# A change to a kernel

A Trainium2 kernel in raw Bass. Each change is traced through the code before it is run; then its result is given, and at the end why.

## The inputs

The reference program's inputs, by name, type and shape:

~~~text
x: float32 [16, 112, 112, 96]
L0_conv_qkv_w: float32 [96, 288]
L0_conv_qkv_b: float32 [288]
L0_conv_proj_w: float32 [96, 96]
L0_conv_proj_b: float32 [96]
L0_conv_rel_bias: float32 [169, 3]
L0_conv_ln1_g: float32 [96]
L0_conv_ln1_b: float32 [96]
L0_conv_ln2_g: float32 [96]
L0_conv_ln2_b: float32 [96]
L0_conv_fc1_w: float32 [96, 384]
L0_conv_fc1_b: float32 [384]
L0_conv_fc2_w: float32 [384, 96]
L0_conv_fc2_b: float32 [96]
L1_conv_dw_kernel: float32 [3, 3, 1, 96]
L1_conv_dw_bias: float32 [96]
L1_conv_pw_kernel: float32 [1, 1, 96, 96]
L1_conv_pw_bias: float32 [96]
L1_conv_gamma: float32 [96]
L1_conv_beta: float32 [96]
L1_conv_moving_mean: float32 [96]
L1_conv_moving_var: float32 [96]
~~~

## The kernel

This version passes the check below.

~~~python
from contextlib import ExitStack
import numpy as np
import concourse.bass as bass
from concourse import mybir
ALU = mybir.AluOpType
ACT = mybir.ActivationFunctionType
F32 = mybir.dt.float32
AX_X = mybir.AxisListType.X
WS, SHIFT = 7, 3
NT = WS * WS
HW, C, HEADS = 112, 96, 3
HD = C // HEADS
NWIN = HW // WS
TOK = WS * HW
PT_ = WS * NWIN
HALF = TOK // 2
HID = 4 * C
MC = HID // 128
PAIRS = NWIN // 2
GROUPS = [(0, 3), (3, 3), (6, 2)]
HEAD_ORDER = ((0, 1, 2), (2, 0, 1))
HALVES = ((0, 4), (4, 3))
SCALE = float(HD) ** -0.5
LN_EPS, BN_EPS = 1e-4, 1e-3
MASKED = -100.0
MAP_W = HW + 2
AREA = 10
AREAS = 5
TOP_ROWS, LOW_ROWS = 5, 2
ACT_NORM = 4
LOOP_FIRST = 6
KEYS = 4 * 16
UNROLL = 4
def swin_conv_kernel(nc, x, qkv_w, qkv_b, proj_w, proj_b, rel_bias_rt, ln1_g, ln1_b, ln2_g, ln2_b,
                     fc1_w, fc1_b, fc2_w, fc2_b, dw_kernel, dw_bias, pw_kernel, pw_bias, gamma, beta,
                     moving_mean, moving_var, eye, rolled_eye, mask, head_blocks, out):
    B = x.shape[0]
    NS = B * NWIN
    LOOPS = (NS - 3 - LOOP_FIRST) // UNROLL
    x_chunks = x.rearrange("b h (c j) f -> (b h c) (j f)", j=WS)
    out_rows = out.rearrange("b h w f -> (b h) w f")
    def nth(strip, tiles, tile):
        if isinstance(strip, int) and strip > NS - 1:
            return tiles * NS
        return tiles * strip + tile + 1
    def wait(eng, sem, count):
        if isinstance(count, int) and count <= 0:
            return
        eng.wait_ge(sem, count)
    def has(strip):
        return not isinstance(strip, int) or 0 <= strip < NS
    def start(value, most):
        if isinstance(value, int):
            return value
        return nc.s_assert_within(value, 0, most,
                                  skip_runtime_bounds_check_because="it follows from the strip's number")
    def steps(eng, step, first=-2):
        for t in range(first, LOOP_FIRST):
            step(t, t % UNROLL)
        with eng.Fori(0, LOOPS) as it:
            for u in range(UNROLL):
                step(it * UNROLL + (LOOP_FIRST + u), (LOOP_FIRST + u) % UNROLL)
        for t in range(LOOP_FIRST + UNROLL * LOOPS, NS + 4):
            step(t, t % UNROLL)
    def is_zero(value, period):
        return 1 - (value + period - 1) // period
    def area_of_strip(s):
        k = s % NWIN
        own = k % 2 + (k + 1) // NWIN + is_zero(s % (2 * NWIN), 2 * NWIN) * 3 \
            + is_zero((s + NWIN) % (2 * NWIN), 2 * NWIN) * 4
        return own * AREA
    def area_below_strip(s):
        k = (s + 1) % NWIN
        below = k % 2 + (k + 1) // NWIN + is_zero((s + 1) % (2 * NWIN), 2 * NWIN) * 4 \
            + is_zero((s + 1 + NWIN) % (2 * NWIN), 2 * NWIN) * 3
        return below * AREA
    with ExitStack() as ctx:
        def sb(name, *shape):
            return ctx.enter_context(nc.sbuf_tensor(name, list(shape), F32))
        def sem(name):
            return ctx.enter_context(nc.semaphore(name))
        ident = sb("ident", 128, 128)
        roll = sb("roll", PT_, PT_)
        heads = sb("heads", 128, 4, C)
        table = sb("table", 128, 2, PAIRS * HEADS, NT)
        wqkv = sb("wqkv", C, 2 * C + 4 * HD)
        wproj = sb("wproj", C + 1, C)
        w1 = sb("w1", C, HID)
        w2 = sb("w2", 128, MC, C)
        wpw = sb("wpw", C + 1, C)
        taps = sb("taps", C, 9)
        cols = sb("cols", C, 8)
        bqkv = sb("bqkv", C, 3)
        bfc1 = sb("bfc1", 128, MC)
        minus_half = sb("minus_half", 128, WS)
        x_in = sb("x_in", PT_, 4, WS, C)
        xn = sb("xn", PT_, WS, C)
        x1 = sb("x1", PT_, WS, C)
        x1n = sb("x1n", PT_, WS, C)
        o_tile = sb("o_tile", HW, 2, WS, C)
        xT = sb("xT", C, NWIN, 64)
        qT = sb("qT", C, TOK + 16)
        kT = sb("kT", C, TOK)
        kbd = sb("kbd", C, HEADS + 1, TOK)
        prob = sb("prob", 128, PAIRS * HEADS, 64)
        vbd = sb("vbd", 128, 2, NWIN * C)
        probT = sb("probT", 128, 4, 3, 128)
        attnT = sb("attnT", C + 1, NT, NWIN)
        x1T = sb("x1T", C, TOK)
        hT = sb("hT", 128, MC, TOK)
        acc = sb("acc", C + 1, 2, WS, HW)
        ymap = sb("ymap", C, AREAS * AREA, MAP_W)
        smax = sb("smax", 128, PAIRS * HEADS)
        ssum = sb("ssum", 128, PAIRS * HEADS)
        srec = sb("srec", 128, PAIRS * HEADS)
        ln = [{name: sb(f"{name}{i}", PT_, *shape) for name, shape in
               (("stats", (WS, 6)), ("sum", (WS,)), ("diff", (WS,)), ("dev", (WS,)), ("between", (WS,)),
                ("within", (WS,)), ("minus_mean", (WS,)), ("var_eps", (WS,)), ("rstd", (WS,)),
                ("offset", (WS,)))} for i in (1, 2)]
        bank = [ctx.enter_context(nc.psum_tensor(f"bank{i}", [128, 512], F32)) for i in range(8)]
        const_loaded, rows_loaded = sem("const_loaded"), sem("rows_loaded")
        bias_loaded, bias_doubled, row_moved = sem("bias_loaded"), sem("bias_doubled"), sem("row_moved")
        pool_cleared, dve_set, pe_set, pool_set = sem("pool_cleared"), sem("dve_set"), sem("pe_set"), sem("pool_set")
        x_loaded = [sem(f"x_loaded{i}") for i in range(4)]
        out_stored = [sem(f"out_stored{i}") for i in range(2)]
        k_ready = sem("k_ready")
        xt_psum, q_psum, k_psum, v_psum = sem("xt_psum"), sem("q_psum"), sem("k_psum"), sem("v_psum")
        s_psum, pt_psum, o_psum, proj_psum = sem("s_psum"), sem("pt_psum"), sem("o_psum"), sem("proj_psum")
        x1t_psum, h_psum, y_psum, yt_psum = sem("x1t_psum"), sem("h_psum"), sem("y_psum"), sem("yt_psum")
        pw_psum = sem("pw_psum")
        xt_ready, q_ready, k_copied, exp_done = sem("xt_ready"), sem("q_ready"), sem("k_copied"), sem("exp_done")
        pt_ready, o_ready, x1t_ready = sem("pt_ready"), sem("o_ready"), sem("x1t_ready")
        h_ready, ymap_ready, out_ready = sem("h_ready"), sem("ymap_ready"), sem("out_ready")
        xn_ready, x1n_ready = sem("xn_ready"), sem("x1n_ready")
        s_biased, max_ready, sum_done, rec_ready = sem("s_biased"), sem("max_ready"), sem("sum_done"), sem("rec_ready")
        v_ready, y_ready, x1_ready = sem("v_ready"), sem("y_ready"), sem("x1_ready")
        stats_done = [sem("stats1_done"), sem("stats2_done")]
        parts_done = [sem("parts1_done"), sem("parts2_done")]
        halves_done = [sem("halves1_done"), sem("halves2_done")]
        ln_ready = [sem("ln1_ready"), sem("ln2_ready")]
        top_done, low_done = sem("top_done"), sem("low_done")
        shifted, p_ready = sem("shifted"), sem("p_ready")
        rstd_done = [sem("rstd1_done"), sem("rstd2_done")]
        scale_ready = [sem("scale1_ready"), sem("scale2_ready")]
        xn_rest, x1n_rest = sem("xn_rest"), sem("x1n_rest")
        bias0 = hT[:, 0, 0:HEADS * NT]
        maskt = hT[:, 1, 0:4 * NT].rearrange("p (a b m) -> p a b m", a=2, b=2)
        pw_raw = hT[0:C, 2, 0:C]
        qkv_raw = hT[0:C, 2, C:4 * C]
        proj_row = hT[0:1, 2, 4 * C:5 * C]
        w1_raw = x1T[:, 0:HID]
        rows = x1[0:1].rearrange("p j f -> p (j f)")
        proj_b_row, pw_b_row, gamma_row, beta_row, mean_row, var_row, one_row = (
            rows[:, i * C:(i + 1) * C] for i in range(7))
        scratch = x1n[0:1].rearrange("p j f -> p (j f)")
        inv_row, var_eps, row_a, row_b, pw_row, std_row, mh_row = (scratch[:, i * C:(i + 1) * C] for i in range(7))
        block = ctx.enter_context(nc.Block())
        @block.sync
        def _(sp):
            const = [
                (ident[:], eye), (roll[:], rolled_eye), (heads[:], head_blocks), (maskt, mask),
                (qkv_raw, qkv_w), (wproj[0:C], proj_w), (w1_raw, fc1_w),
                (w2[:], fc2_w.rearrange("(m p) n -> p m n", p=128)),
                (pw_raw, pw_kernel.rearrange("a b i o -> (a b i) o")),
                (taps[:], dw_kernel),
                (bqkv[:], qkv_b),
                (bfc1[:], fc1_b),
            ] + [(cols[:, i:i + 1], v.rearrange("(f u) -> f u", u=1))
                 for i, v in enumerate((ln1_g, ln1_b, ln2_g, ln2_b, fc2_b, dw_bias))]
            for dst, src in const:
                sp.dma_start(dst, src).then_inc(const_loaded, 16)
            for dst, src in ((proj_b_row, proj_b), (pw_b_row, pw_bias), (gamma_row, gamma), (beta_row, beta),
                             (mean_row, moving_mean), (var_row, moving_var)):
                sp.dma_start(dst, src.rearrange("(u f) -> u f", u=1)).then_inc(rows_loaded, 16)
            def load(t, phase):
                s = t + 3
                if not has(s):
                    return
                slot = (phase + 3) % UNROLL
                wait(sp, x1_ready, nth(t - 1, 2, 1))
                image, k = s // NWIN, s % NWIN
                first = (image * HW + k * WS + SHIFT) * NWIN
                wrapped = (image * HW + (k + 1) % NWIN * WS) * NWIN
                top = (WS - SHIFT) * NWIN
                dst = x_in[:, slot].rearrange("p j f -> p (j f)")
                sp.dma_start(dst[0:top], x_chunks[bass.ds(start(first, B * HW * NWIN - top), top)]).then_inc(x_loaded[slot], 16)
                sp.dma_start(dst[top:PT_], x_chunks[bass.ds(start(wrapped, B * HW * NWIN - (PT_ - top)), PT_ - top)]).then_inc(x_loaded[slot], 16)
            def spread_keys(t):
                if not has(t + 1):
                    return
                wait(sp, s_psum, nth(t, 3, 2))
                wait(sp, k_copied, nth(t + 1, 2, 1))
                for h, part in ((0, 1), (1, 2), (2, 0), (2, 3)):
                    hp = slice(h * HD, (h + 1) * HD)
                    sp.dma_start(kbd[hp, part, :], kT[hp, :]).then_inc(k_ready, 16)
            def store(t, phase):
                i = t - 4
                if not has(i):
                    return
                slot = phase % 2
                wait(sp, out_ready, nth(i, 2, 1))
                image, k = i // NWIN, (i + 1) % NWIN
                top = image * HW + k * WS + 2
                low = image * HW + (k + 1) % NWIN * WS
                for row, at, n in ((top, 0, TOP_ROWS), (low, TOP_ROWS, LOW_ROWS)):
                    sp.dma_start(out_rows[bass.ds(start(row, B * HW - n), n)].rearrange("r w f -> w r f"),
                                 o_tile[:, slot, at:at + n]).then_inc(out_stored[slot], 16)
            def step(t, phase):
                load(t, phase)
                spread_keys(t)
                store(t, phase)
            sp.wait_ge(pool_cleared, 1)
            side = 2 * WS - 1
            for jx in range(WS):
                for ry in range(WS):
                    n = jx * WS + ry
                    src = rel_bias_rt[:, WS - 1 - jx:side - jx, WS - 1 - ry:side - ry]
                    sp.dma_start(bias0[n:n + 1], src).then_inc(bias_loaded, 16)
            load(-3, 1)
            sp.wait_ge(bias_loaded, 16 * NT)
            sp.dma_start(bias0[64:64 + NT], bias0[0:NT]).then_inc(bias_doubled, 16)
            sp.wait_ge(dve_set, 6)
            sp.dma_start(wproj[C:C + 1], proj_row).then_inc(row_moved, 16)
            sp.wait_ge(dve_set, 12)
            sp.dma_start(wpw[C:C + 1], pw_row).then_inc(row_moved, 16)
            sp.wait_ge(pool_cleared, 2)
            steps(sp, step)
            stores = [(NS + 1) // 2, NS // 2]
            sp.wait_ge(out_stored[1], 32 * stores[0])
            sp.wait_ge(out_stored[0], 32 * stores[1])
        @block.tensor
        def _(pe):
            pe.wait_ge(const_loaded, 16 * 18)
            pe.wait_ge(rows_loaded, 16 * 6)
            for i in range(3):
                pe.matmul(bank[0][0:C, i:i + 1], qkv_raw[:, i * C:(i + 1) * C], cols[:, 1:2], start=True, stop=True)
            for m in range(MC):
                pe.matmul(bank[1][:, m:m + 1], w1_raw[:, m * 128:(m + 1) * 128], cols[:, 3:4], start=True, stop=True)
            pe.matmul(bank[2][0:1, 0:C], cols[:, 5:6], pw_raw, start=True, stop=True).then_inc(pe_set, 1)
            pe.wait_ge(dve_set, 3)
            pe.matmul(bank[3][0:1, 0:C], bqkv[:, 2:3], wproj[0:C], start=True, stop=True).then_inc(pe_set, 1)
            pe.wait_ge(dve_set, 9)
            pe.matmul(bank[4][0:C, 0:C], one_row, inv_row, start=True, stop=True).then_inc(pe_set, 1)
            pe.wait_ge(dve_set, 14)
            pe.wait_ge(row_moved, 32)
            pe.wait_ge(pool_cleared, 2)
            def scores(t):
                if not has(t):
                    return
                wait(pe, q_ready, nth(t, 2, 1))
                wait(pe, k_ready, KEYS * nth(t, 1, 0))
                for g, (first, n) in enumerate(GROUPS):
                    if g == 0:
                        wait(pe, xt_ready, nth(t + 1, 2, 1))
                    elif g == 1:
                        wait(pe, y_ready, nth(t - 2, 2, 1))
                    else:
                        wait(pe, ymap_ready, nth(t - 2, 2, 1))
                    for p in range(n):
                        for side in range(2):
                            w = 2 * (first + p) + side
                            mm = pe.matmul(bank[g][64 * side:64 * side + 64, p * HEADS * NT:(p + 1) * HEADS * NT],
                                           qT[:, w * NT:w * NT + 64],
                                           kbd[:, 1 - (first + p) % 2:4 - (first + p) % 2, w * NT:(w + 1) * NT],
                                           start=True, stop=True)
                    mm.then_inc(s_psum, 1)
            def queries_keys(t):
                if not has(t + 1):
                    return
                wait(pe, xt_ready, nth(t + 1, 2, 1))
                for u in range(2):
                    if u == 0:
                        wait(pe, pt_ready, nth(t - 1, 4, 1))
                    else:
                        wait(pe, ymap_ready, nth(t - 2, 2, 0))
                    pe.matmul(bank[3 + u][0:C, 0:HALF], wqkv[:, 0:C], xT[:, 8 * u:8 * u + 8, 0:NT],
                              start=True, stop=True).then_inc(q_psum, 1)
                for u in range(2):
                    if u == 0:
                        wait(pe, x1_ready, nth(t - 1, 2, 0))
                    else:
                        wait(pe, o_ready, nth(t - 1, 2, 1))
                    pe.matmul(bank[5 + u][0:C, 0:HALF], wqkv[:, C:2 * C], xT[:, 8 * u:8 * u + 8, 0:NT],
                              start=True, stop=True).then_inc(k_psum, 1)
            def values(t, tiles):
                if not has(t + 1):
                    return
                for i in tiles:
                    wait(pe, s_biased, nth(t, 3, i + 1))
                    for j in range(8):
                        for side in range(2):
                            rhs = wqkv[:, 2 * C + side * 2 * HD:2 * C + (side + 1) * 2 * HD]
                            mm = pe.matmul(bank[1 + i][64 * side:64 * side + 64, j * 2 * HD:(j + 1) * 2 * HD],
                                           xT[:, 8 * i + j], rhs, start=True, stop=True)
                    mm.then_inc(v_psum, 1)
            def turn_x1(t):
                if not has(t - 1):
                    return
                wait(pe, x1n_ready, nth(t - 1, 1, 0))
                wait(pe, x1n_rest, nth(t - 1, 1, 0))
                for i, (js, b) in enumerate(((range(0, 4), 7), (range(4, 7), 0))):
                    if i == 0:
                        wait(pe, x1_ready, nth(t - 1, 2, 1))
                    else:
                        wait(pe, s_biased, nth(t, 3, 0))
                    for a, j in enumerate(js):
                        mm = pe.transpose(bank[b][0:C, a * PT_:(a + 1) * PT_], x1n[:, j, :], ident[0:PT_, 0:PT_])
                    mm.then_inc(x1t_psum, 1)
            def hidden(t, half):
                if not has(t - 1):
                    return
                for i in range(MC * half, MC * (half + 1)):
                    m = i % MC
                    first, n = ((0, 4), (4, 3))[half]
                    if m == 0:
                        wait(pe, x1t_ready, nth(t - 1, 2, half))
                    if i < 2:
                        wait(pe, k_copied, nth(t + 1, 2, i))
                    elif i == 2:
                        wait(pe, x1t_ready, nth(t - 1, 2, 0))
                    else:
                        wait(pe, h_ready, nth(t - 1, 6, i - 3))
                    pe.matmul(bank[5 + i % 3][:, 0:n * PT_], w1[:, m * 128:(m + 1) * 128],
                              x1T[:, first * PT_:(first + n) * PT_], start=True, stop=True).then_inc(h_psum, 1)
            def second_layer(t):
                if not has(t - 1):
                    return
                for half, (first, n) in enumerate(((0, 4), (4, 3))):
                    wait(pe, h_ready, nth(t - 1, 6, 3 * half + 2))
                    if half == 0:
                        wait(pe, x1t_ready, nth(t - 1, 2, 1))
                    else:
                        wait(pe, v_ready, nth(t + 1, 2, 0))
                    for a in range(n):
                        j = first + a
                        for m in range(MC):
                            mm = pe.matmul(bank[half][0:PT_, a * C:(a + 1) * C], hT[:, m, j * PT_:(j + 1) * PT_],
                                           w2[:, m, :], start=(m == 0), stop=(m == MC - 1))
                    mm.then_inc(y_psum, 1)
            def turn_probs(t, d):
                wait(pe, p_ready, nth(t, 3, (2 * d + 1) // 3))
                if d == 0:
                    wait(pe, v_ready, nth(t + 1, 2, 1))
                elif d < 3:
                    wait(pe, q_ready, nth(t + 1, 2, d - 1))
                    wait(pe, out_ready, nth(t - 4, 2, d - 1))
                else:
                    wait(pe, pt_ready, nth(t, 4, 0))
                b = bank[(2, 3, 4, 2)[d]]
                for i, slot in enumerate((0, 4, 2)):
                    mm = pe.transpose(b[:, i * 128:(i + 1) * 128], prob[:, 6 * d + slot:6 * d + slot + 2, :], ident[:])
                mm.then_inc(pt_psum, 1)
            def weigh_values(t, phase, d):
                if d == 0:
                    wait(pe, v_ready, nth(t, 2, 1))
                    wait(pe, h_ready, nth(t - 1, 6, 3))
                if d == 2:
                    wait(pe, h_ready, nth(t - 1, 6, 4))
                wait(pe, pt_ready, nth(t, 4, d))
                b, v = bank[5 + d // 2], vbd[:, phase % 2]
                for j in range(4):
                    w = 4 * d + j
                    at = (w % 8) * NT
                    side = 64 * (j % 2)
                    for h in range(HEADS):
                        mm = pe.matmul(b[h * HD:(h + 1) * HD, at:at + NT], v[:, w * C + h * HD:w * C + (h + 1) * HD],
                                       probT[:, d, j // 2 if h < 2 else 2, side:side + NT], start=True, stop=True)
                if d % 2:
                    mm.then_inc(o_psum, 1)
            def attend(t, phase):
                if not has(t):
                    return
                turn_probs(t, 0)
                turn_probs(t, 1)
                turn_probs(t, 2)
                weigh_values(t, phase, 0)
                turn_probs(t, 3)
                for d in range(1, 4):
                    weigh_values(t, phase, d)
            def turn_x(t):
                if not has(t + 2):
                    return
                wait(pe, xn_ready, nth(t + 2, 1, 0))
                wait(pe, xn_rest, nth(t + 2, 1, 0))
                for i, (js, perm, b) in enumerate(((range(3, 7), ident[0:PT_, 0:PT_], 7),
                                                   (range(0, 3), roll[:], 0))):
                    if i == 0:
                        wait(pe, h_ready, nth(t - 1, 6, 5))
                    else:
                        wait(pe, y_ready, nth(t - 1, 2, 0))
                    for a, j in enumerate(js):
                        mm = pe.transpose(bank[b][0:C, a * PT_:(a + 1) * PT_], xn[:, j, :], perm)
                    mm.then_inc(xt_psum, 1)
            def pointwise(t, phase):
                if not has(t - 4):
                    return
                wait(pe, top_done, nth(t - 4, 9, 8))
                wait(pe, low_done, nth(t - 4, 9, 8))
                for i, ((first, n), b) in enumerate(zip(HALVES, (3, 4))):
                    wait(pe, q_ready, nth(t + 1, 2, i))
                    wait(pe, ymap_ready, nth(t - 2, 2, 1))
                    wait(pe, out_ready, nth(t - 5, 2, i))
                    for a in range(n):
                        mm = pe.matmul(bank[b][0:HW, a * C:(a + 1) * C], acc[:, phase % 2, first + a, :], wpw[:],
                                       start=True, stop=True)
                    mm.then_inc(pw_psum, 1)
            def turn_y(t):
                if not has(t - 1):
                    return
                for i, (first, n, b) in enumerate(((0, 4, 4), (4, 3, 2))):
                    wait(pe, y_ready, nth(t - 1, 2, i))
                    wait(pe, pt_ready, nth(t, 4, i + 2))
                    for a in range(n):
                        mm = pe.transpose(bank[b][0:C, a * PT_:(a + 1) * PT_], x1[:, first + a, :],
                                          ident[0:PT_, 0:PT_])
                    mm.then_inc(yt_psum, 1)
            def project(t):
                if not has(t):
                    return
                wait(pe, o_ready, nth(t, 2, 1))
                for i, (first, n, b) in enumerate(((0, 4, 5), (4, 3, 7))):
                    if i == 1:
                        wait(pe, xt_ready, nth(t + 2, 2, 0))
                    for a in range(n):
                        j = first + a
                        col = j - SHIFT if j >= SHIFT else j - SHIFT + WS
                        mm = pe.matmul(bank[b][0:PT_, a * C:(a + 1) * C],
                                       attnT[:, col * WS:(col + 1) * WS, :], wproj[:],
                                       start=True, stop=True)
                    mm.then_inc(proj_psum, 1)
            def step(t, phase):
                scores(t)
                queries_keys(t)
                values(t, (0,))
                turn_x1(t)
                values(t, (1,))
                hidden(t, 0)
                pointwise(t, phase)
                hidden(t, 1)
                second_layer(t)
                attend(t, phase)
                turn_x(t)
                turn_y(t)
                project(t)
            steps(pe, step)
        @block.scalar
        def _(act):
            act.wait_ge(dve_set, 14)
            act.wait_ge(pool_cleared, 2)
            def exps(t, g):
                if not has(t):
                    return
                first, n = GROUPS[g]
                wait(act, shifted, nth(t, 3, g))
                p = prob[:, HEADS * first:HEADS * (first + n), 0:NT]
                act.activation(p, p, ACT.Exp).then_inc(exp_done, 1)
            def queries(t):
                if not has(t + 1):
                    return
                wait(act, s_psum, nth(t, 3, 2))
                for u in range(2):
                    wait(act, q_psum, nth(t + 1, 2, u))
                    act.activation(qT[:, u * HALF:(u + 1) * HALF], bank[3 + u][0:C, 0:HALF], ACT.Identity,
                                   bias=bqkv[:, 0:1], scale=SCALE).then_inc(q_ready, 1)
            def keys(t):
                if not has(t + 1):
                    return
                wait(act, k_ready, KEYS * nth(t, 1, 0))
                for u in range(2):
                    wait(act, k_psum, nth(t + 1, 2, u))
                    act.activation(kT[:, u * HALF:(u + 1) * HALF], bank[5 + u][0:C, 0:HALF], ACT.Identity,
                                   bias=bqkv[:, 1:2]).then_inc(k_copied, 1)
            def outputs(t, phase):
                if not has(t - 4):
                    return
                slot = phase % 2
                wait(act, out_stored[slot], 32 * ((t - 4) // 2))
                for i, ((first, n), b) in enumerate(zip(HALVES, (3, 4))):
                    wait(act, pw_psum, nth(t - 4, 2, i))
                    act.copy(o_tile[:, slot, first:first + n],
                             bank[b][0:HW, 0:n * C].rearrange("p (r f) -> p r f", r=n)).then_inc(out_ready, 1)
            def normalise(which, s, dst, src, ready):
                b = ln[which]
                wait(act, scale_ready[which], nth(s, 1, 0))
                for j in range(ACT_NORM):
                    last = act.activation(dst[:, j], src[:, j], ACT.Identity, bias=b["offset"][:, j:j + 1],
                                          scale=b["rstd"][:, j:j + 1])
                last.then_inc(ready, 1)
            def x1_turned(t):
                if not has(t - 1):
                    return
                wait(act, h_psum, nth(t - 2, 6, 5))
                for i, (first, n, b) in enumerate(((0, 4, 7), (4, 3, 0))):
                    wait(act, x1t_psum, nth(t - 1, 2, i))
                    act.copy(x1T[:, first * PT_:(first + n) * PT_], bank[b][0:C, 0:n * PT_]).then_inc(x1t_ready, 1)
            def gelus(t, half):
                if not has(t - 1):
                    return
                wait(act, y_psum, nth(t - 2, 2, 1))
                for i in range(MC * half, MC * (half + 1)):
                    m = i % MC
                    first, n = ((0, 4), (4, 3))[half]
                    wait(act, h_psum, nth(t - 1, 6, i))
                    act.activation(hT[:, m, first * PT_:(first + n) * PT_], bank[5 + i % 3][:, 0:n * PT_],
                                   ACT.Gelu_apprx_tanh, bias=bfc1[:, m:m + 1]).then_inc(h_ready, 1)
            def probs_turned(t):
                if not has(t):
                    return
                wait(act, o_psum, nth(t - 1, 2, 1))
                for d in range(4):
                    wait(act, pt_psum, nth(t, 4, d))
                    act.copy(probT[:, d].rearrange("p i n -> p (i n)"), bank[(2, 3, 4, 2)[d]][:, 0:384])\
                        .then_inc(pt_ready, 1)
            def attention_out(t):
                if not has(t):
                    return
                wait(act, proj_psum, nth(t - 1, 2, 1))
                far = (WS - SHIFT) * WS
                for u in range(2):
                    wait(act, o_psum, nth(t, 2, u))
                    src = bank[5 + u][0:C, 0:8 * NT].rearrange("p (w n) -> p w n", w=8)
                    dst = attnT[0:C].rearrange("p n w -> p w n")
                    act.copy(dst[:, 8 * u:8 * u + 8, 0:far], src[:, :, 0:far])
                    inner = 8 - u
                    last = act.copy(dst[:, 8 * u + 1:8 * u + 1 + inner, far:], src[:, 0:inner, far:])
                    if u == 1:
                        last = act.copy(dst[:, 0, far:], src[:, 7, far:])
                    last.then_inc(o_ready, 1)
            def x_turned(t):
                if not has(t + 2):
                    return
                wait(act, v_psum, nth(t + 1, 2, 1))
                for i, (first, n, b) in enumerate(((0, 4, 7), (4, 3, 0))):
                    wait(act, xt_psum, nth(t + 2, 2, i))
                    src = bank[b][0:C, 0:n * PT_].rearrange("p (n w) -> p n w", w=NWIN)
                    dst = xT[:].rearrange("p w n -> p n w")[:, first * WS:(first + n) * WS, :]
                    act.copy(dst, src).then_inc(xt_ready, 1)
            def into_map(t, phase):
                if not has(t - 1):
                    return
                s = t - 1
                wait(act, top_done, nth(t - 3, 9, 8))
                wait(act, low_done, nth(t - 3, 9, 8))
                area = area_of_strip(s)
                if phase == 0:
                    parts = [(0, 4, area + 2), (4, 3, area + 6 + (s % NWIN + 1) // NWIN)]
                else:
                    parts = [(0, 7, area + 2)]
                parts.append((5, 2, area_below_strip(s)))
                for i, ((first, n), b) in enumerate(zip(HALVES, (4, 2))):
                    wait(act, yt_psum, nth(s, 2, i))
                    src = bank[b][0:C, 0:n * PT_].rearrange("p (j r c) -> p j r c", j=n, r=WS)
                    for r0, nr, row in parts:
                        dst = ymap[:, bass.ds(start(row, AREAS * AREA - nr), nr), 1:1 + HW].rearrange("p r (c j) -> p j r c", j=WS)
                        last = act.activation(dst[:, first:first + n], src[:, :, r0:r0 + nr, :], ACT.Relu,
                                              bias=cols[:, 4:5])
                    last.then_inc(ymap_ready, 1)
            def step(t, phase):
                queries(t)
                if has(t - 1):
                    wait(act, x1t_psum, nth(t - 2, 2, 1))
                    normalise(1, t - 1, x1n, x1, x1n_ready)
                keys(t)
                x1_turned(t)
                for g in range(3):
                    exps(t, g)
                gelus(t, 0)
                outputs(t, phase)
                gelus(t, 1)
                if has(t + 2):
                    wait(act, xt_psum, nth(t + 1, 2, 1))
                    normalise(0, t + 2, xn, x_in[:, (phase + 2) % UNROLL], xn_ready)
                probs_turned(t)
                attention_out(t)
                x_turned(t)
                into_map(t, phase)
            steps(act, step)
        @block.vector
        def _(dve):
            dve.memset(attnT[C:C + 1], 1.0)
            dve.memset(acc[C:C + 1], 1.0)
            dve.memset(one_row, 1.0).then_inc(dve_set, 1)
            dve.wait_ge(const_loaded, 16 * 18)
            dve.wait_ge(rows_loaded, 16 * 6)
            dve.wait_ge(pe_set, 1)
            dve.tensor_tensor(bfc1[:], bank[1][:, 0:MC], bfc1[:], ALU.add).then_inc(dve_set, 1)
            dve.tensor_tensor(bqkv[:], bank[0][0:C, 0:3], bqkv[:], ALU.add).then_inc(dve_set, 1)
            dve.wait_ge(dve_set, 3)
            dve.tensor_scalar(bqkv[:, 0:1], bqkv[:, 0:1], SCALE, None, ALU.mult).then_inc(dve_set, 1)
            dve.tensor_scalar(wqkv[:, 0:2 * C], qkv_raw[:, 0:2 * C], cols[:, 0:1], None, ALU.mult)
            raw_heads = qkv_raw[:, 2 * C:3 * C].rearrange("p (h f) -> p h f", h=HEADS)
            v_heads = wqkv[:, 2 * C:].rearrange("p (h f) -> p h f", h=4)
            dve.tensor_scalar(v_heads[:, 0:2], raw_heads[:, 0:3:2], cols[:, 0:1], None, ALU.mult)
            dve.tensor_scalar(v_heads[:, 2:4], raw_heads[:, 1:3], cols[:, 0:1], None, ALU.mult)\
                .then_inc(dve_set, 1)
            dve.wait_ge(pe_set, 2)
            dve.tensor_tensor(proj_row, bank[3][0:1, 0:C], proj_b_row, ALU.add).then_inc(dve_set, 1)
            dve.tensor_scalar(w1[:], w1_raw, cols[:, 2:3], None, ALU.mult).then_inc(dve_set, 1)
            dve.tensor_scalar(var_eps, var_row, BN_EPS, None, ALU.add).then_inc(dve_set, 1)
            dve.wait_ge(pool_set, 1)
            dve.tensor_tensor(inv_row, std_row, gamma_row, ALU.mult).then_inc(dve_set, 1)
            dve.tensor_tensor(row_a, bank[2][0:1, 0:C], pw_b_row, ALU.add).then_inc(dve_set, 1)
            dve.wait_ge(dve_set, 10)
            dve.tensor_tensor(row_b, row_a, mean_row, ALU.subtract).then_inc(dve_set, 1)
            dve.wait_ge(dve_set, 11)
            dve.tensor_tensor(row_a, row_b, inv_row, ALU.mult).then_inc(row_step := sem("row_step"), 1)
            dve.wait_ge(row_step, 1)
            dve.tensor_tensor(pw_row, row_a, beta_row, ALU.add).then_inc(dve_set, 1)
            dve.wait_ge(pe_set, 3)
            dve.tensor_tensor(wpw[0:C], bank[4][0:C, 0:C], pw_raw, ALU.mult).then_inc(dve_set, 1)
            dve.wait_ge(bias_doubled, 16)
            for last_strip in range(2):
                for p in range(PAIRS):
                    m = maskt[:, last_strip, p // (PAIRS - 1)]
                    for i, h in enumerate(HEAD_ORDER[p % 2]):
                        last = dve.tensor_tensor(table[:, last_strip, HEADS * p + i], bias0[:, h * NT:(h + 1) * NT],
                                                 m, ALU.add)
            last.then_inc(dve_set, 1)
            dve.wait_ge(dve_set, 14)
            dve.wait_ge(pool_cleared, 2)
            dve.wait_ge(row_moved, 32)
            def add_bias(t, phase, g):
                if not has(t):
                    return
                first, n = GROUPS[g]
                if g == 0:
                    wait(dve, pt_psum, nth(t - 1, 4, 3))
                wait(dve, s_psum, nth(t, 3, g))
                which = (t % NWIN + 1) // NWIN if phase == UNROLL - 1 else 0
                bias = (table[:, which] if isinstance(which, int) else table[:, bass.ds(start(which, 1), 1)].squeeze(1))
                dst = prob[:, HEADS * first:HEADS * (first + n), 0:NT]
                dve.tensor_tensor(dst,
                                  bank[g][:, 0:n * HEADS * NT].rearrange("p (a m) -> p a m", m=NT),
                                  bias[:, HEADS * first:HEADS * (first + n)],
                                  ALU.add).then_inc(s_biased, 1)
            def find_max(t, g):
                if not has(t):
                    return
                first, n = GROUPS[g]
                at = slice(HEADS * first, HEADS * (first + n))
                wait(dve, s_biased, nth(t, 3, g))
                dve.tensor_reduce(smax[:, at], prob[:, at, 0:NT], AX_X, ALU.max).then_inc(max_ready, 1)
            def add_up(t, g):
                if not has(t):
                    return
                first, n = GROUPS[g]
                at = slice(HEADS * first, HEADS * (first + n))
                wait(dve, exp_done, nth(t, 3, g))
                p = prob[:, HEADS * first:HEADS * (first + n), 0:NT]
                dve.tensor_reduce(ssum[:, at], p, AX_X, ALU.add).then_inc(sum_done, 1)
                wait(dve, sum_done, nth(t, 3, g))
                dve.reciprocal(srec[:, at], ssum[:, at]).then_inc(rec_ready, 1)
            def tap(t, phase, i):
                c = t - 3
                if not has(c):
                    return
                dy, dx = i // 3 - 1, i % 3
                top = area_below_strip(c) + 1 + dy
                low = top + TOP_ROWS + ((c + 1) % NWIN + 1) // NWIN
                if i == 0:
                    wait(dve, ymap_ready, nth(c + 1, 2, 1))
                    wait(dve, pw_psum, nth(t - 5, 2, 1))
                for row, at, n, done in ((top, 0, TOP_ROWS, top_done), (low, TOP_ROWS, LOW_ROWS, low_done)):
                    src = ymap[:, bass.ds(start(row, AREAS * AREA - n), n), dx:dx + HW]
                    dst = acc[0:C, (phase + 1) % 2, at:at + n, :]
                    if i == 0:
                        dve.tensor_scalar(dst, src, taps[:, 0:1], None, ALU.mult).then_inc(done, 1)
                    else:
                        wait(dve, done, nth(c, 9, i - 1))
                        dve.scalar_tensor_tensor(out=dst, in0=src, scalar=taps[:, i:i + 1], in1=dst,
                                                 op0=ALU.mult, op1=ALU.add).then_inc(done, 1)
            def values(t, phase, i):
                if not has(t + 1):
                    return
                wait(dve, o_psum, nth(t - 1, 2, 1))
                wait(dve, v_psum, nth(t + 1, 2, i))
                src = bank[1 + i][:].rearrange("p (g w h f) -> p g w h f", g=2, w=4, h=2)
                dst = vbd[:, (phase + 1) % 2, 8 * i * C:8 * (i + 1) * C].rearrange(
                    "p (g w h f) -> p g w h f", g=2, w=4, h=HEADS)
                dve.tensor_tensor(dst[:, :, :, 0:2].rearrange("p g w h f -> p (g w) h f"),
                                  src[:, :, :, 0].rearrange("p g w f -> p (g w) f").unsqueeze(2).broadcast_to([128, 8, 2, HD]),
                                  heads[:, 0, 0:2 * HD].rearrange("p (h f) -> p h f", h=2).unsqueeze(1).broadcast_to([128, 8, 2, HD]),
                                  ALU.mult)
                dve.tensor_tensor(dst[:, :, :, 2], src[:, :, :, 1],
                                  heads[:, :, 2 * HD:].unsqueeze(1).broadcast_to([128, 2, 4, HD]),
                                  ALU.mult).then_inc(v_ready, 1)
            def norm_stats(which, s, src, eps):
                b = ln[which]
                for j in range(WS):
                    last = dve.bn_stats(b["stats"][:, j], src[:, j])
                last.then_inc(stats_done[which], 1)
                st = b["stats"]
                wait(dve, stats_done[which], nth(s, 1, 0))
                dve.tensor_tensor(b["sum"][:], st[:, :, 1], st[:, :, 4], ALU.add)
                dve.tensor_tensor(b["diff"][:], st[:, :, 1], st[:, :, 4], ALU.subtract)
                dve.tensor_tensor(b["dev"][:], st[:, :, 2], st[:, :, 5], ALU.add).then_inc(parts_done[which], 1)
                wait(dve, parts_done[which], nth(s, 1, 0))
                dve.tensor_scalar(b["minus_mean"][:], b["sum"][:], -0.5, None, ALU.mult)
                dve.scalar_tensor_tensor(out=b["between"][:], in0=b["diff"][:], scalar=0.25, in1=b["diff"][:],
                                         op0=ALU.mult, op1=ALU.mult)
                dve.tensor_scalar(b["within"][:], b["dev"][:], 1.0 / C, eps, ALU.mult, ALU.add)\
                    .then_inc(halves_done[which], 1)
                wait(dve, halves_done[which], nth(s, 1, 0))
                dve.tensor_tensor(b["var_eps"][:], b["between"][:], b["within"][:], ALU.add)\
                    .then_inc(ln_ready[which], 1)
            def norm_x(t, phase):
                if not has(t + 2):
                    return
                slot = (phase + 2) % UNROLL
                wait(dve, xn_ready, nth(t + 1, 1, 0))
                wait(dve, xn_rest, nth(t + 1, 1, 0))
                wait(dve, x_loaded[slot], 32 * ((t + 2) // UNROLL + 1))
                norm_stats(0, t + 2, x_in[:, slot], LN_EPS)
            def add_x1(t):
                if not has(t - 1):
                    return
                wait(dve, x1n_ready, nth(t - 1, 1, 0))
                wait(dve, x1n_rest, nth(t - 1, 1, 0))
                wait(dve, x1_ready, nth(t - 1, 2, 1))
                for i, (first, n) in enumerate(((0, 4), (4, 3))):
                    wait(dve, y_psum, nth(t - 1, 2, i))
                    js = slice(first, first + n)
                    dve.tensor_tensor(x1[:, js], bank[i][0:PT_, 0:n * C].rearrange("p (j f) -> p j f", j=n),
                                      x1[:, js], ALU.add).then_inc(y_ready, 1)
            def add_x(t, phase):
                if not has(t):
                    return
                wait(dve, yt_psum, nth(t - 1, 2, 1))
                for i, (first, n, b) in enumerate(((0, 4, 5), (4, 3, 7))):
                    wait(dve, proj_psum, nth(t, 2, i))
                    js = slice(first, first + n)
                    dve.tensor_tensor(x1[:, js], bank[b][0:PT_, 0:n * C].rearrange("p (j f) -> p j f", j=n),
                                      x_in[:, phase, js], ALU.add).then_inc(x1_ready, 1)
                wait(dve, x1_ready, nth(t, 2, 1))
                norm_stats(1, t, x1, LN_EPS)
            def step(t, phase):
                for g in range(3):
                    add_bias(t, phase, g)
                for g in range(3):
                    find_max(t, g)
                tap(t, phase, 0)
                tap(t, phase, 1)
                values(t, phase, 0)
                tap(t, phase, 2)
                values(t, phase, 1)
                for g in range(3):
                    add_up(t, g)
                norm_x(t, phase)
                tap(t, phase, 3)
                add_x1(t)
                for i in range(4, 9):
                    tap(t, phase, i)
                add_x(t, phase)
            steps(dve, step)
        @block.gpsimd
        def _(pool):
            pool.memset(bias0, 0.0).then_inc(pool_cleared, 1)
            pool.memset(mh_row, -0.5)
            pool.memset(minus_half[:], -0.5)
            pool.memset(kbd[:], 0.0)
            pool.memset(prob[:], 0.0)
            pool.memset(xT[:], 0.0)
            pool.memset(qT[:, TOK:], 0.0)
            pool.memset(ymap[:], 0.0).then_inc(pool_cleared, 1)
            pool.wait_ge(pool_cleared, 2)
            pool.wait_ge(dve_set, 8)
            pool.tensor_tensor(std_row, var_eps, mh_row, ALU.pow).then_inc(pool_set, 1)
            def shift(t, g):
                if not has(t):
                    return
                first, n = GROUPS[g]
                wait(pool, max_ready, nth(t, 3, g))
                p = prob[:, HEADS * first:HEADS * (first + n), 0:NT]
                m = smax[:, HEADS * first:HEADS * (first + n)].unsqueeze(2).broadcast_to([128, HEADS * n, NT])
                pool.tensor_tensor(p, p, m, ALU.subtract).then_inc(shifted, 1)
            def divide(t, g):
                if not has(t):
                    return
                first, n = GROUPS[g]
                wait(pool, rec_ready, nth(t, 3, g))
                p = prob[:, HEADS * first:HEADS * (first + n), 0:NT]
                r = srec[:, HEADS * first:HEADS * (first + n)].unsqueeze(2).broadcast_to([128, HEADS * n, NT])
                pool.tensor_tensor(p, p, r, ALU.mult).then_inc(p_ready, 1)
            def root(which, s, dst, src, done):
                b = ln[which]
                wait(pool, ln_ready[which], nth(s, 1, 0))
                pool.tensor_tensor(b["rstd"][:], b["var_eps"][:], minus_half[0:PT_], ALU.pow)\
                    .then_inc(rstd_done[which], 1)
                wait(pool, rstd_done[which], nth(s, 1, 0))
                pool.tensor_tensor(b["offset"][:], b["minus_mean"][:], b["rstd"][:], ALU.mult)\
                    .then_inc(scale_ready[which], 1)
                for j in range(ACT_NORM, WS):
                    last = pool.tensor_scalar(dst[:, j], src[:, j], b["minus_mean"][:, j:j + 1],
                                              b["rstd"][:, j:j + 1], ALU.add, ALU.mult)
                last.then_inc(done, 1)
            def step(t, phase):
                if has(t - 1):
                    wait(pool, x1t_psum, nth(t - 2, 2, 1))
                    root(1, t - 1, x1n, x1, x1n_rest)
                shift(t, 0)
                shift(t, 1)
                shift(t, 2)
                for g in range(3):
                    divide(t, g)
                if has(t + 2):
                    wait(pool, xt_psum, nth(t + 1, 2, 1))
                    root(0, t + 2, xn, x_in[:, (phase + 2) % UNROLL], xn_rest)
            steps(pool, step)
_F = "float32"
_BLOCK = "L0_conv_"
_CONV = "L1_conv_"
_INS = ([_BLOCK + n for n in ("qkv_w", "qkv_b", "proj_w", "proj_b", "rel_bias", "ln1_g", "ln1_b", "ln2_g", "ln2_b",
                              "fc1_w", "fc1_b", "fc2_w", "fc2_b")]
        + [_CONV + n for n in ("dw_kernel", "dw_bias", "pw_kernel", "pw_bias", "gamma", "beta", "moving_mean",
                               "moving_var")])
def constants():
    eye = np.eye(128, dtype=_F)
    rolled = np.zeros((PT_, PT_), _F)
    for r in range(WS):
        for w in range(NWIN):
            rolled[r * NWIN + (w + 1) % NWIN, r * NWIN + w] = 1.0
    col, row = np.arange(NT) // WS, np.arange(NT) % WS
    far_col, far_row = col >= WS - SHIFT, row >= WS - SHIFT
    apart_col = far_col[:, None] != far_col[None, :]
    apart_row = far_row[:, None] != far_row[None, :]
    mask = np.zeros((128, 2, 2, NT), _F)
    for last_strip in range(2):
        for last_pair in range(2):
            for side in range(2):
                apart = (apart_row if last_strip else np.zeros_like(apart_row)) | (
                    apart_col if last_pair and side else np.zeros_like(apart_col))
                mask[64 * side:64 * side + NT, last_strip, last_pair] = np.where(apart, MASKED, 0.0)
    blocks = np.zeros((128, 4, C), _F)
    blocks[0:64, :, 0:HD] = 1.0
    blocks[64:128, :, HD:2 * HD] = 1.0
    blocks[0:64, 0:2, 2 * HD:] = 1.0
    blocks[64:128, 2:4, 2 * HD:] = 1.0
    return {"eye": eye, "rolled_eye": rolled, "mask": mask, "head_blocks": blocks}
def kernel(**inputs):
    import concourse.bacc as bacc
    from concourse.bass_utils import run_bass_kernel_spmd
    nc = bacc.Bacc("TRN2", target_bir_lowering=False, num_devices=1)
    arrays, args = {}, []
    def give(name, a):
        a = np.ascontiguousarray(a)
        arrays[name] = a
        args.append(nc.dram_tensor(name, a.shape, mybir.dt.from_np(a.dtype), kind="ExternalInput").ap())
    give("in_x", inputs["x"])
    for name in _INS:
        a = np.asarray(inputs[name])
        if name.endswith("rel_bias"):
            side = 2 * WS - 1
            a = a.reshape(side, side, HEADS)[::-1, ::-1].transpose(2, 1, 0)
        elif name.endswith("qkv_b"):
            a = a.reshape(3, C).T
        elif name.endswith("fc1_b"):
            a = a.reshape(MC, 128).T
        elif name.endswith("dw_kernel"):
            a = a.reshape(9, C).T
        give("in_" + name, a)
    for name, a in constants().items():
        give("const_" + name, a)
    shape = tuple(inputs["x"].shape)
    args.append(nc.dram_tensor("out_0", shape, F32, kind="ExternalOutput").ap())
    swin_conv_kernel(nc, *args)
    r = run_bass_kernel_spmd(nc, [arrays], core_ids=[0])
    return r.results[0]["out_0"]
~~~

## The check

Each version is built for the chip and then run in the instruction-level simulator with its race detector on. The run must end, and the outputs must be finite and agree with the reference within bounds. A version can fail by a data race, a semaphore race, a deadlock, NaN or inf, wrong values, a read of memory that it has not written, or a refusal by the build. The simulator fills memory that was never written with NaN and refuses most reads of bytes that still belong to an earlier tile.

## Change 1, to the kernel above

~~~diff
--- before.py
+++ after.py
@@ -435,11 +435,11 @@
                 turn_x1(t)
                 values(t, (1,))
                 hidden(t, 0)
+                hidden(t, 1)
                 pointwise(t, phase)
-                hidden(t, 1)
                 second_layer(t)
+                turn_x(t)
                 attend(t, phase)
-                turn_x(t)
                 turn_y(t)
                 project(t)
             steps(pe, step)
@@ -493,21 +493,21 @@
                 for i, (first, n, b) in enumerate(((0, 4, 7), (4, 3, 0))):
                     wait(act, x1t_psum, nth(t - 1, 2, i))
                     act.copy(x1T[:, first * PT_:(first + n) * PT_], bank[b][0:C, 0:n * PT_]).then_inc(x1t_ready, 1)
-            def gelus(t, half):
+            def gelus(t):
                 if not has(t - 1):
                     return
                 wait(act, y_psum, nth(t - 2, 2, 1))
-                for i in range(MC * half, MC * (half + 1)):
-                    m = i % MC
+                for i in range(2 * MC):
+                    half, m = i // MC, i % MC
                     first, n = ((0, 4), (4, 3))[half]
                     wait(act, h_psum, nth(t - 1, 6, i))
                     act.activation(hT[:, m, first * PT_:(first + n) * PT_], bank[5 + i % 3][:, 0:n * PT_],
                                    ACT.Gelu_apprx_tanh, bias=bfc1[:, m:m + 1]).then_inc(h_ready, 1)
-            def probs_turned(t):
+            def probs_turned(t, tiles):
                 if not has(t):
                     return
                 wait(act, o_psum, nth(t - 1, 2, 1))
-                for d in range(4):
+                for d in tiles:
                     wait(act, pt_psum, nth(t, 4, d))
                     act.copy(probT[:, d].rearrange("p i n -> p (i n)"), bank[(2, 3, 4, 2)[d]][:, 0:384])\
                         .then_inc(pt_ready, 1)
@@ -526,15 +526,15 @@
                     if u == 1:
                         last = act.copy(dst[:, 0, far:], src[:, 7, far:])
                     last.then_inc(o_ready, 1)
-            def x_turned(t):
+            def x_turned(t, i):
                 if not has(t + 2):
                     return
+                first, n, b = ((0, 4, 7), (4, 3, 0))[i]
                 wait(act, v_psum, nth(t + 1, 2, 1))
-                for i, (first, n, b) in enumerate(((0, 4, 7), (4, 3, 0))):
-                    wait(act, xt_psum, nth(t + 2, 2, i))
-                    src = bank[b][0:C, 0:n * PT_].rearrange("p (n w) -> p n w", w=NWIN)
-                    dst = xT[:].rearrange("p w n -> p n w")[:, first * WS:(first + n) * WS, :]
-                    act.copy(dst, src).then_inc(xt_ready, 1)
+                wait(act, xt_psum, nth(t + 2, 2, i))
+                src = bank[b][0:C, 0:n * PT_].rearrange("p (n w) -> p n w", w=NWIN)
+                dst = xT[:].rearrange("p w n -> p n w")[:, first * WS:(first + n) * WS, :]
+                act.copy(dst, src).then_inc(xt_ready, 1)
             def into_map(t, phase):
                 if not has(t - 1):
                     return
@@ -562,17 +562,18 @@
                     normalise(1, t - 1, x1n, x1, x1n_ready)
                 keys(t)
                 x1_turned(t)
+                gelus(t)
                 for g in range(3):
                     exps(t, g)
-                gelus(t, 0)
                 outputs(t, phase)
-                gelus(t, 1)
                 if has(t + 2):
                     wait(act, xt_psum, nth(t + 1, 2, 1))
                     normalise(0, t + 2, xn, x_in[:, (phase + 2) % UNROLL], xn_ready)
-                probs_turned(t)
+                probs_turned(t, range(0, 3))
+                x_turned(t, 0)
+                probs_turned(t, range(3, 4))
+                x_turned(t, 1)
                 attention_out(t)
-                x_turned(t)
                 into_map(t, phase)
             steps(act, step)
         @block.vector
@@ -743,10 +744,10 @@
                 values(t, phase, 0)
                 tap(t, phase, 2)
                 values(t, phase, 1)
+                norm_x(t, phase)
+                tap(t, phase, 3)
                 for g in range(3):
                     add_up(t, g)
-                norm_x(t, phase)
-                tap(t, phase, 3)
                 add_x1(t)
                 for i in range(4, 9):
                     tap(t, phase, i)
@@ -800,11 +801,11 @@
                 shift(t, 0)
                 shift(t, 1)
                 shift(t, 2)
-                for g in range(3):
-                    divide(t, g)
                 if has(t + 2):
                     wait(pool, xt_psum, nth(t + 1, 2, 1))
                     root(0, t + 2, xn, x_in[:, (phase + 2) % UNROLL], xn_rest)
+                for g in range(3):
+                    divide(t, g)
             steps(pool, step)
 _F = "float32"
 _BLOCK = "L0_conv_"
~~~

### Trace

1. The diff in order.
 - PE `step`: `hidden(t, 1)` goes before `pointwise`, and `turn_x` before `attend`. Banks are 5–7 (hidden), 3/4 (pointwise), 7/0 (`turn_x`) and 2–6 (attend).
 - ACT `gelus`: one call over `i` 0..5, touching banks 5–7, `hT`, `h_psum`, `h_ready`.
 - ACT `probs_turned(t, tiles)`: split by tile, touching banks 2, 3, 4, 2, `probT`, `pt_ready`.
 - ACT `x_turned(t, i)`: split by half, touching banks 7/0, `xT`, `xt_ready`.
 - ACT `step`: gelus before exps; probs 0–2, x half 0, prob 3, x half 1, then `attention_out`.
 - DVE `step`: `norm_x` and tap 3 before the three `add_up`.
 - Pool `step`: `root(0, t + 2, ...)` before the divides.

2. `hidden(t, 1)` ahead of `pointwise`. Does any wait of the hidden tiles need something that `pointwise` enabled? They use `x1t_ready nth(t-1,2,half)` and `h_ready nth(t-1,6,i-3)`. For t=1, i=3 needs `h_ready` 1, i=5 needs 3. ACT raises these in `gelus`, which now precedes exps and outputs and needs only `h_psum` and `y_psum nth(t-2,2,1)`, from the previous step. `pointwise` uses banks 3/4, hidden 5/6/7, so no bank is shared. `outputs` needs `pw_psum`, issued after hidden without needing exps: its waits are taps of strip t-4 (DVE step t-1), `q_ready`, `ymap_ready(t-2)`, `out_ready(t-5)`. No cycle.

3. `gelus` loop numbering: `half, m = i // MC, i % MC` with MC=3 gives (0,0),(0,1),(0,2),(1,0),(1,1),(1,2), the same tiles and banks 5,6,7,5,6,7 as before. The wait on `y_psum` is taken once rather than twice, at the same count, and comes before any write of `hT`. Six increments of `h_ready` remain, in order.

4. Exps after gelus: can gelus depend on exps? Gelus need hidden, which needs `x1t_ready` (ACT `x1_turned`, earlier), `k_copied` (earlier) and `turn_x1`, whose waits are `x1n_ready`, `x1n_rest`, `x1_ready(t-1)` and `s_biased nth(t,3,0)`. PE also passes `values(t,(1,))`, needing `s_biased nth(t,3,2)`, DVE's first work in the step. `exp_done` occurs nowhere in that chain, so it is acyclic.

5. `turn_x` before `attend`, deadlock side. It needs `xn_ready(t+2)` and `xn_rest(t+2)`. ACT `normalise(0)` stands before every `probs_turned`, so it does not need `pt_psum` of this step. It needs `scale_ready` from pool `root`, which needs `ln_ready` from DVE `norm_x`. In the old positions pool divides stood before `root`, and DVE `add_up` before `norm_x`; both are now after. The second half waits `y_ready nth(t-1,2,0)` from `add_x1`; that needs `add_up` (exps) and `y_psum` of `second_layer`, which PE issues just before. Nothing there needs `attend(t)`.

6. `turn_x` into bank 7. Prior bank users are `project(t-1)` (read by `add_x`, covered by `x1_ready(t-1)` in `turn_x1`), `turn_x1`, and hidden i=2 and 5; `h_ready nth(t-1,6,5)` covers the last. At t=0 that count is 6·(-1)+6=0, skipped. The last user is then `turn_x(-1)`, read by `x_turned(-1)`, and `queries_keys(0)` waits `xt_ready nth(1,2,1)` = 4. Covered.

7. `turn_x` into bank 0 at t=0. `y_ready nth(-1,2,0)` = -1 is skipped, and `turn_x1(0)` with its `s_biased` wait does not run. Bank 0 holds `scores(0)` group 0, read by `add_bias(0,·,0)`. Formerly `attend` supplied `p_ready`; that now comes later. Is the write ordered after the read? `values(0,(0,))` waits `s_biased nth(0,3,1)` = 2, so group 0 (count 1) has been read. This holds because all `s_biased` increments come from DVE, which the Trainium skill's PSUM page calls a strict FIFO queue. For t≥1 `y_ready` itself applies. Closed by that `values` wait.

8. Bank traffic afterwards. `attend` uses banks 2,3,4 and 5,6; ACT reads 7 and 0 meanwhile. `project` i=1 writes 7 after `xt_ready nth(t+2,2,0)`; `scores(t+1)` writes 0 after `xt_ready nth(t+2,2,1)`. `turn_y` writes 4 and 2 after `pt_ready` tiles 2 and 3. The PSUM page's rule against two engines on one bank and quadrant is kept.

9. Split ACT tail. `probs_turned(3)` needs `pt_psum` 4, issued after `weigh_values(0)`, which needs only `pt_ready` 1. `x_turned(t,0)` in between needs `xt_psum(t+2,0)`, issued before `attend`, and `v_psum(t+1)`, earlier. Both halves take the `v_psum` wait before writing `xT`, and PE's q/k reads precede the v matmuls. Eight `weigh_values` waits still resolve.

10. `attention_out` now follows `x_turned`, so `xt_ready` no longer implies `o_ready`. Who used that implication? `queries_keys` waits `o_ready nth(t-1,2,1)` itself for bank 6; bank 5 has `x1_ready(t-1,0)`; `project` waits `o_ready` outright. At the end (t=NS-1, no `queries_keys`), hidden's bank 6 follows `project(t-1)` on PE, which waited `o_ready`. Closed.

11. `xn_rest` no longer implies the divides are done. `srec` is rewritten by `add_up(t)` and read by divide(t-1): `add_bias` group 0 waits `pt_psum nth(t-1,4,3)`, reached only after `p_ready nth(t-1,3,2)`. That also protects `prob` and `smax`. Divide still waits `rec_ready`, which follows exps and so the shift.

12. The `ln[0]` buffers: `norm_x` keeps waits on `xn_ready` and `xn_rest` of strip t+1, so pool's and ACT's reads are over before the rewrite. `root` still waits `xt_psum nth(t+1,2,1)` before `xn` changes. `x_loaded` for strip t+2 comes from `load(t-1)`, which waits `x1_ready(t-2)`: past work. Tap 3 keeps its `done` wait on tap 2.

13. `xt_psum` no longer implies `o_psum`. `vbd` writes and `probT` writes wait `o_psum nth(t-1,2,1)` themselves. In the last steps, t=NS and beyond, `turn_x`, `attend` and `project` drop out and `nth` clamps to reachable totals. No new operand kinds or allocations appear.

14. Weighing: the riskiest new access is the early `turn_x` write of bank 0 at t=0, closed by the `s_biased` wait in `values`. No cycle or lost ordering remains, and arithmetic is unchanged, so a pass is expected.

Verdict before the run: it passes the check (chance of passing: 90 in 100).

### Result

The version failed with a data race.

~~~text
PsumBankConflict: PSUM bank conflict (core 0): PE WRITE(bank1) and the earlier DVE READ(bank1) both use PSUM bank 1, partitions 0-31, and nothing orders them: the earlier instruction is DVE instruction #16860 and engine PE is only synchronized with DVE instructions through #16859.
Prior Instruction I-8678 : DVE TensorTensor wait:S[s_psum]>=767 out=[dt.float32@prob_set+576:[[1536, 128], [64, 9], [1, 49]]] in=[dt.float32@bank1_set:[[512, 128], [1, 441]], dt.float32@table_set+1617:[[2352, 128], [1, 441]]] op=AluOpType.add  update:S[s_biased]++1
Current Instruction I-4436 :  PE Matmult wait:S[v_ready]>=512 out=[dt.float32@bank1_set:[[512, 112], [1, 96]]] in=[dt.float32@w2_set:[[288, 128], [1, 96]], dt.float32@hT_set+448:[[2352, 128], [1, 112]]] start_tensor_calc=True stop_tensor_calc=False tile_size=(128, 128) tile_position=(0, 0) 
~~~

## Trying a fix

DVE's `s_psum` 767 is `nth(255, 3, 1)`: `add_bias` reads group 1 in bank 1. PE's `v_ready` 512 is the clamped total with `NS` 256: `second_layer(255)`, half 1. There `values` drops out, and `turn_x1` awaits only `s_biased` 766. Formerly `exps` preceded `gelus`, so `h_ready` implied `s_biased`; moving `gelus(t)` ahead of `exps` removed that. `second_layer` must await `s_biased` 767 just before writing bank 1.

The same move, with `hidden(t, 1)` before `pointwise`, also took away `h_ready`'s implication of `out_ready`. At t=256 `attend` is absent, so `turn_y` writes bank 4 while `outputs` may still read `pointwise`'s result; its `pt_ready` wait is clamped. `turn_y` needs `out_ready` `nth(t - 4, 2, 1)`.

~~~diff
--- before.py
+++ after.py
@@ -332,4 +332,5 @@
                     else:
                         wait(pe, v_ready, nth(t + 1, 2, 0))
+                        wait(pe, s_biased, nth(t, 3, 1))
                     for a in range(n):
                         j = first + a
@@ -411,4 +412,5 @@
                     wait(pe, y_ready, nth(t - 1, 2, i))
                     wait(pe, pt_ready, nth(t, 4, i + 2))
+                    wait(pe, out_ready, nth(t - 4, 2, 1))
                     for a in range(n):
                         mm = pe.transpose(bank[b][0:C, a * PT_:(a + 1) * PT_], x1[:, first + a, :],
~~~

Both bank writes now follow the reads they replace. Neither wait closes a cycle: `s_biased` comes from DVE's first work in the step, and `out_ready` needs `pointwise`, which PE issues earlier. Counts clamp to 768 and 512, both reached; early `out_ready` counts are skipped. The other banks in steps 255 to 259 keep explicit waits. The remaining risk is another implied ordering in the drain that the first conflict hid. Chance of passing: 88 in 100.

The patched version passed the check.

The run confirms that the patched version passes the simulator's check; it was not run on a chip. The patch cures the first conflict. It keeps the whole change. The `turn_y` wait was not tested alone, so its need rests on the code.

"Counts clamp to 768 and 512" is wrong for `out_ready`: `turn_y` last runs at t=256 and asks for 506. "keep explicit waits" is too strong: in step 255, bank 2 rests on `p_ready`, which follows Pool's `max_ready` wait.

## Why change 1 failed

The deciding rule is the Trainium skill's PSUM page: two engines must be kept apart by bank × quadrant. An overlap on a chip would raise `PSUM_COLLISION` and could give wrong scores; how often the timing would produce one is not run.

Before the change, ACT's queue order protected both banks: `exps` waited `shifted`, which follows `max_ready` and all three `add_bias`, and `outputs` stood before the last `gelus`.

The trace in hindsight. Step 4 examined `gelus` before `exps` only for a cycle and never asked which reads `h_ready` had implied were finished. Step 7 rightly used the `s_biased` wait in `values` at t=0, but no step asked at which t that wait is absent. Step 13 checked "t=NS and beyond", and step 10 looked at t=NS-1 only for banks that await `o_ready`. Working out `if not has(t + 1): return` in `values` at t=255 would have shown the fault.

Step 8's claim that the bank rule is kept is false, and so is step 14's "No cycle or lost ordering remains". Step 9 also miscounts, without effect on the result: `weigh_values` has seven waits per strip, not eight, and `weigh_values(0)` waits for `v_ready` and `h_ready` as well as `pt_ready`.

Step 2 missed the second fault: it asked whether `pointwise` and `hidden` share a bank, not what the last `h_ready` had implied about `outputs`. No run shows this pair; the code does, and the patched version closes it.

To carry over. When work on one engine is reordered, list every read and write, in PSUM or SBUF, that its semaphores had implied was finished, and do not look only for cycles among the waits. Check each at the tail steps where `has(t + 1)` or `has(t)` drops a stage and a clamped count is already met.
